# A change to a kernel

A Trainium2 kernel in raw Bass. Each change is traced through the code before it is run; then its result is given, and at the end why.

## The kernel

This version passes the check below. Parts that the changes do not touch are left out, as marked.

~~~python
from collections import namedtuple
from contextlib import ExitStack
import concourse.bass as bass
from concourse import mybir
ALU = mybir.AluOpType
ACT = mybir.ActivationFunctionType
AX_X = mybir.AxisListType.X
F32 = mybir.dt.float32
BF16 = mybir.dt.bfloat16
U32 = mybir.dt.uint32
P = 128
BANK = 512
QUAD = 32
# ... lines 14 to 18 left out
MAGIC = 1.5 * 2 ** 22
TIES_DOWN = 1.0 + 2.0 ** -22
def at_least(eng, sem, value):
    if not isinstance(value, int) or value > 0:
        eng.wait_ge(sem, value)
Job = namedtuple("Job", "name src val mag tot res sc nb gain exponent magic done read")
class Steps:
    def __init__(self, eng, sem):
        self.eng, self.sem, self.count, self.last = eng, sem, 0, None
    def did(self, instruction, signal=None, value=None):
        if signal is None:
            self.count += 1
            signal, value = self.sem, self.count
        instruction.then_inc(signal, 1)
        self.last = signal, value
        return self.last
    def after(self, step=None):
        signal, value = step or self.last
        self.eng.wait_ge(signal, value)
    def restart(self):
        if self.count:
            self.eng.wait_ge(self.sem, self.count)
            self.eng.sem_clear(self.sem)
        self.count, self.last = 0, None
def xattn_fp4_ffn_kernel(nc, x, ctx, mask, wq, bq, wk, bk, wv, bv, wo, bo, w_gate, w_up, w_down, out):
    BATCH, SEQ, D = x.shape
    KEYS = ctx.shape[1]
    INNER = w_gate.shape[0]
    DK = 32
    HEADS = D // DK
    KC = D // P
    IC = INNER // P
    GH = P // DK
    GROUPS = HEADS // GH
    GW = GH * KEYS
    PC = 3
# ... lines 55 to 60 stand in the diff
    CW = INNER // CHUNKS
    HALF = INNER // 2
    SM_SCALE = float(DK) ** -0.5
    HI, LO = 0, 1
    PRODUCTS = [(HI, HI), (HI, LO), (LO, HI)]
    h_fills = [range(c, min(c + 4, IC)) for c in range(0, IC, 4)]
    H_PARTS = [slice(0, 2 * CW), slice(2 * CW, 3 * CW), slice(3 * CW, INNER)]
# ... lines 68 to 75 stand in the diff
        def sem(name):
            return es.enter_context(nc.semaphore(name))
        bank = [es.enter_context(nc.psum_tensor(f"bank{n}", [P, BANK], F32)) for n in range(8)]
        gate_ps = [bank[0], bank[2]]
        up_ps = [bank[1], bank[3]]
        down_ps = bank[4]
        ring = bank[5:8]
        score_ps = [ring[2], bank[1], ring[0], bank[2]]
        h_ps = [ring[1], bank[0], bank[3]]
        wqT = sb("wqT", [P, 2, KC, D], BF16)
        woT = sb("woT", [P, 2, KC, D], BF16)
# ... lines 87 to 93 stand in the diff
        bq3 = sb("bq3", [3 * QUAD, D], BF16)
        bk_col = sb("bk_col", [P, GROUPS])
        bv_col = sb("bv_col", [P, KC])
        bv_rep = sb("bv_rep", [P, 2, KC, P], BF16)
# ... lines 98 to 113 stand in the diff
               (("stats", 6), ("mean_var", 2), ("var_eps", 1), ("rstd", 1), ("shift", 1))] for n in range(2)]
        minus_half = sb("minus_half", [P, 1])
        eps = sb("eps", [P, 1])
# ... lines 117 to 156 stand in the diff
         ln2_stats, ln2_rstd, xn2_ready, xq_exp, xq_magic, xq_ready, xqT_ps, xqT_hi, xqT_lo) = (
             sem(n) for n in (
                 "mask_ready xb_ready ln1_stats ln1_rstd xn_ready xnT_ps xnT_hi xnT_lo q_ps qT_hi qT_lo "
                 "s_ps s_max exp_done p_ready pT_ps pT_hi pT_lo oT_ps oT_hi oT_lo o_ps x1_done x1_kept "
                 "ln2_stats ln2_rstd xn2_ready xq_exp xq_magic xq_ready xqT_ps xqT_hi xqT_lo").split())
        (gu_ps, tanh_done, h_done, hq_exp, ha_relu, ha_whole, ha_sum, ha_ready, hq_magic, hq_ready, hT_ps, hT_hi, hT_lo, down_done, out_ready,
# ... lines 163 to 174 stand in the diff
            return t.rearrange("p (k t) -> p k t", k=KC)
        def blocks(t):
            return t.rearrange("p (b k) -> p b k", k=FP4_BLOCK)
        def spread(sc, row, nb):
            return sc[:, row, 0:nb].unsqueeze(2).to_broadcast([P, nb, FP4_BLOCK])
        def tiles(eng, step):
# ... lines 181 to 185 left out
            step(TILES - 2, TILES - 1, None)
            step(TILES - 1, None, None)
        block = es.enter_context(nc.Block())
        @block.sync
# ... lines 190 to 225 stand in the diff
            def tile_rows(t):
                sp.dma_start(x_in, x_t[bass.ds(t, 1)].rearrange("a p d -> (a p) d")).then_inc(x_loaded, 16)
            def mask_rows(pos):
                sp.dma_start(mask_raw[:], mask_t[bass.ds(pos, 1)].rearrange("a p k -> (a p) k")).then_inc(mask_loaded, 16)
            def tile_and_mask(t, pos):
                tile_waits(t)
# ... lines 232 to 252 stand in the diff
                tile_and_mask(j + (BATCH - 1) * TPB, j)
        @block.gpsimd
# ... lines 255 to 282 stand in the diff
            def rsqrt(n, done, value):
                _, mean_var, var_eps, rstd, shift = ln[n]
                own.did(pool.tensor_tensor(var_eps[:], mean_var[:, 1:2], eps[:], ALU.add))
                own.after()
# ... lines 287 to 290 left out
            def step(f, a, n):
                if n is not None:
                    pool.wait_ge(ln1_stats, n + 1)
                    rsqrt(0, ln1_rstd, n + 1)
                if f is not None:
                    pool.wait_ge(ha_sum, f + 1)
                    own.did(pool.tensor_tensor(ha_total, ha_magic, ha_total, ALU.subtract))
                    own.after()
                    own.did(pool.tensor_tensor(blocks(ha_quant), blocks(ha_total), spread(h_sc[:, 0], 2, HALF // FP4_BLOCK),
                                               ALU.mult), ha_ready, f + 1)
                if a is not None:
                    pool.wait_ge(ln2_stats, a + 1)
                    rsqrt(1, ln2_rstd, a + 1)
                if n is not None:
                    if a is None:
                        pool.wait_ge(prep_lo, len(fills))
                    at_least(pool, x1_done, n)
                    own.did(pool.tensor_tensor(xb, x_in, bo_all[:], ALU.add), xb_ready, n + 1)
                own.restart()
            tiles(pool, step)
        @block.tensor
        def _(pe):
            pe.wait_ge(consts_done, 1)
            waited = set()
            def split_product(dst, left, right, first=True, last=True):
                for n, (i, j) in enumerate(PRODUCTS):
                    ins = pe.matmul(dst, left(i), right(j), start=first and n == 0,
                                    stop=last and n == len(PRODUCTS) - 1)
                return ins
            for n, (kind, what) in enumerate(fills):
                ps = bank[n % 8]
                at_least(pe, prep_lo, n - 7)
                if kind == "weight":
                    which, _, kc = what
                    if which not in waited:
                        waited.add(which)
                        pe.wait_ge(raw_sems[which], 16)
                    for r in range(KC):
                        ins = pe.transpose(ps[:, r * P:(r + 1) * P],
                                           attn_raw[which][:, r, kc * P:(kc + 1) * P], ident[:])
                elif kind == "ctx":
                    if what == 0:
                        pe.wait_ge(ctx_loaded, 16)
                    for b in range(BATCH):
                        ins = pe.transpose(ps[:, b * KEYS:(b + 1) * KEYS],
# ... lines 336 to 357 stand in the diff
                                            kc == 0, kc == KC - 1)
                ins.then_inc(prep_ps, 1)
# ... lines 360 to 384 stand in the diff
                    cols = slice(c * CW, (c + 1) * CW)
                    for kc in range(KC):
                        for i, j in PRODUCTS:
                            for which, ps in ((0, gate_ps[c % 2]), (1, up_ps[c % 2])):
                                ins = pe.matmul(ps[:, 0:CW], xqT[:, i, kc, :], wguT[:, which, j, kc, cols],
                                                start=(kc == 0 and i == j), stop=(kc == KC - 1 and i == LO))
                    ins.then_inc(gu_ps, 1)
                def h_transposes(m):
                    for c, k in enumerate(h_fills[m]):
                        ins = pe.transpose(h_ps[m][:, c * P:(c + 1) * P], hq[:, k * P:(k + 1) * P], ident[:])
                    ins.then_inc(hT_ps, 1)
# ... lines 396 to 401 left out
                if f is not None:
                    pe.wait_ge(xqT_lo, f + 1)
                    if a is not None:
                        pe.wait_ge(exp_done, a * GROUPS + 2)
                    gate_up_chunk(0)
                if a is not None:
                    pe.wait_ge(p_ready, a + 1)
                    flat = probs[:].rearrange("p h k -> p (h k)")
                    for m in range(PC):
                        for u in range(4):
                            g, c = divmod(4 * m + u, PC)
                            col = g * GW + P_OFF[c]
                            ins = pe.transpose(ring[m][0:PW, u * P:(u + 1) * P], flat[:, col:col + PW],
                                               ident[:])
                        ins.then_inc(pT_ps, 1)
                if f is not None:
                    gate_up_chunk(1)
                if a is not None:
                    pe.wait_ge(pT_lo, a * 3 + 3)
# ... lines 421 to 427 stand in the diff
                    pe.wait_ge(xn_ready, n + 1)
                    for kc in range(KC):
                        ins = pe.transpose(ring[1][:, kc * P:(kc + 1) * P], xn[:, kc * P:(kc + 1) * P], ident[:])
                    ins.then_inc(xnT_ps, 1)
                if f is not None:
                    gate_up_chunk(2)
                if a is not None:
                    pe.wait_ge(oT_lo, a + 1)
                    for kc in range(KC):
                        ins = split_product(ring[2][:], lambda s: oT[:, s, kc, :], lambda s: woT[:, s, kc, :],
                                            kc == 0, kc == KC - 1)
                    ins.then_inc(o_ps, 1)
# ... lines 440 to 446 left out
                if n is not None:
# ... lines 448 to 453 left out
                    ins.then_inc(q_ps, 1)
# ... lines 455 to 477 left out
                if a is not None:
                    pe.wait_ge(xq_ready, a + 1)
                    for kc in range(KC):
                        ins = pe.transpose(ring[1][:, kc * P:(kc + 1) * P], xq[:, kc * P:(kc + 1) * P], ident[:])
                    ins.then_inc(xqT_ps, 1)
                if f is not None:
                    down_part(2).then_inc(down_done, 1)
# ... lines 485 to 540 stand in the diff
                    act.activation(tanh_g[:, c % 2, :], gate_ps[c % 2][:, 0:CW], ACT.Tanh, scale=0.5)\
                       .then_inc(tanh_done, 1)
                def h_high(m):
                    act.wait_ge(hT_ps, f * 3 + (m + 1))
                    ks = h_fills[m]
                    act.copy(hT[:, HI, ks.start:ks.stop, :],
                             h_ps[m][:, 0:len(ks) * P].rearrange("p (k n) -> p k n", k=len(ks))).then_inc(hT_hi, 1)
                def exponentials(g):
                    act.wait_ge(s_max, n * GROUPS + (g + 1))
# ... lines 550 to 553 left out
                    ins.then_inc(exp_done, 1)
                if f is not None:
                    at_least(act, out_ready, f)
                    act.copy(x1_cur[:], x1_new[:]).then_inc(x1_kept, 1)
# ... lines 558 to 565 left out
                if a is not None:
                    for m in range(PC):
                        act.wait_ge(pT_ps, a * 3 + (m + 1))
                        act.copy(pT[0:PW, HI, 4 * m:4 * m + 4, :],
                                 ring[m][0:PW, :].rearrange("p (c t) -> p c t", c=4)).then_inc(pT_hi, 1)
# ... lines 571 to 590 left out
                if n is not None:
                    act.wait_ge(mask_loaded, n * 16 + 16)
# ... lines 593 to 595 left out
                if n is not None:
                    act.wait_ge(q_ps, n + 1)
                    act.copy(qT[:, HI], four(ring[0][:])).then_inc(qT_hi, 1)
# ... lines 599 to 609 left out
                if a is not None:
                    act.wait_ge(xqT_ps, a + 1)
                    act.copy(xqT[:, HI], four(ring[1][:])).then_inc(xqT_hi, 1)
# ... lines 613 to 619 left out
        @block.vector
        def _(dve):
# ... lines 622 to 684 stand in the diff
            def top(job):
                step_of(job, dve.tensor_reduce(job.sc[:, 0, 0:job.nb], blocks(job.src), AX_X, ALU.max,
                                               apply_absolute_value=True))
            def scale(job):
# ... lines 689 to 704 left out
            def add(job):
                dve.wait_ge(*job.magic)
                step_of(job, dve.scalar_tensor_tensor(job.tot, job.mag, MAGIC, job.val, ALU.add, ALU.add))
            def subtract(job):
                own.after(marks[job.name])
                step_of(job, dve.scalar_tensor_tensor(job.tot, job.mag, MAGIC, job.tot, ALU.add, ALU.subtract))
            def rescale(job):
                own.after(marks[job.name])
                step_of(job, dve.tensor_tensor(blocks(job.res), blocks(job.tot), spread(job.sc, 2, job.nb), ALU.mult),
                        job.done)
            def h_room_job(name, src, cols, gain, exponent, magic, done, read=()):
# ... lines 716 to 758 stand in the diff
                    ha, hb, hc = (h_room_job(s, h2, H_PARTS[s], 2.0, (hq_exp, f * 3 + (s + 1)), magic, done)
                                  for s, magic, done in ((0, None, None),
# ... lines 761 to 779 left out
                def maximum(g):
                    dve.wait_ge(s_ps, n * GROUPS + (g + 1))
# ... lines 782 to 784 left out
                if n is not None:
                    dve.wait_ge(x_loaded, n * 16 + 16)
# ... lines 787 to 904 left out
def kernel(**inputs):
# ... lines 906 to 911 left out
    for name in _INS:
        a = _np.ascontiguousarray(inputs[name])
        arrays[f"in_{name}_dram"] = a
        args.append(nc.dram_tensor(f"in_{name}_dram", a.shape, _mybir.dt.from_np(a.dtype), kind="ExternalInput").ap())
    for i, (shape, dtype) in enumerate(_OUTS):
        dt = _mybir.dt.from_np(_np.dtype(dtype))
        args.append(nc.dram_tensor(f"out_{i}_dram", shape, dt, kind="ExternalOutput").ap())
# ... lines 919 to 922 left out
~~~

## The check

Each version is built for the chip and then run in the instruction-level simulator with its race detector on. The run must end, and the outputs must be finite and agree with the reference within bounds. A version can fail by a data race, a semaphore race, a deadlock, NaN or inf, wrong values, a read of memory that it has not written, or a refusal by the build. The simulator fills memory that was never written with NaN and refuses most reads of bytes that still belong to an earlier tile. The race detector takes semaphore waits and drains, with what follows from them, as order. Queue order serves between TensorE's matmuls and transposes, except in the row-tile case below; on another engine it does not order a compute instruction's write after an earlier compute instruction's read, whatever the distance. It also counts as data races, when nothing orders them, two engines on one PSUM bank and 32-partition quadrant, reads included; two matmuls from different row tiles of one tiling mode into one bank and quadrant; and two Pool instructions in which different Q7 cores both read or both write the same 16 partitions, the cores being counted from each operand's start partition. A wait on an engine's compute instruction covers its earlier compute instructions. Most reads of SBUF or PSUM bytes last written under another tensor's name are refused, padding included.

## Change 1, to the kernel above

~~~diff
--- before.py
+++ after.py
@@ -55,6 +55,8 @@
     PW = -(-GW // PC)
     P_OFF = [min(c * PW, GW - PW) for c in range(PC)]
     NPC = GROUPS * PC
+    V_BLOCKS = [(c, h, max(c * PW, h * KEYS), min(P_OFF[c] + PW, (h + 1) * KEYS)) for c in range(PC)
+                for h in range(GH) if max(c * PW, h * KEYS) < min(P_OFF[c] + PW, (h + 1) * KEYS)]
     TILES = BATCH * SEQ // P
     TPB = SEQ // P
     CHUNKS = 4
@@ -68,8 +70,8 @@
     x_t = x.rearrange("b (t p) d -> (b t) p d", p=P)
     out_t = out.rearrange("b (t p) d -> (b t) p d", p=P)
     mask_t = mask.rearrange("a b (t p) k -> (a b t) p k", p=P)
-    k_scratch = nc.dram_tensor("k_scratch", [BATCH, P, 2 * GROUPS * GW], BF16, kind="Internal").ap()
-    v_scratch = nc.dram_tensor("v_scratch", [BATCH, PW, 2 * PC * D], BF16, kind="Internal").ap()
+    k_scratch = nc.dram_tensor("k_scratch", [BATCH, P, 2 * GROUPS * KEYS], BF16, kind="Internal").ap()
+    v_scratch = nc.dram_tensor("v_scratch", [BATCH, KEYS, 2 * D], BF16, kind="Internal").ap()
     with ExitStack() as es:
         def sb(name, shape, dt=F32):
             return es.enter_context(nc.sbuf_tensor(name, shape, dt))
@@ -87,7 +89,7 @@
         wguT = sb("wguT", [P, 2, 2, KC, INNER], BF16)
         wdT = sb("wdT", [P, 2, IC, D], BF16)
         k_cur = sb("k_cur", [P, 2, GROUPS, GW], BF16)
-        v_cur = sb("v_cur", [P, 2, PC, D], BF16)
+        v_cur = sb("v_cur", [P, PC, 2, D], BF16)
         ident = sb("ident", [P, P])
         ident_b = sb("ident_b", [P, P], BF16)
         ones_b = sb("ones_b", [3 * QUAD, P], BF16)
@@ -98,16 +100,17 @@
         bo_all = sb("bo_all", [P, D])
         io_room = sb("io_room", [P, 4, D])
         x_in, xb, xn, out_sb = (io_room[:, n, :] for n in range(4))
-        xnT = sb("xnT", [P, 2, KC, P], BF16)
-        qT = sb("qT", [P, 2, GROUPS, P], BF16)
+        t_room = sb("t_room", [P, 4, 2, KC, P], BF16)
+        xnT, qT, oT, xqT = (t_room[:, n] for n in range(4))
         mask_raw = sb("mask_raw", [P, KEYS], mask.dtype)
         mask_b = sb("mask_b", [P, KEYS], BF16)
         neg_max = sb("neg_max", [P, HEADS])
         exp_sum = sb("exp_sum", [P, HEADS])
         inv_sum = sb("inv_sum", [P, HEADS])
         probs = sb("probs", [P, HEADS, KEYS])
-        pT = sb("pT", [P, 2, NPC, P], BF16)
-        oT = sb("oT", [P, 2, KC, P], BF16)
+        ph_room = sb("ph_room", [P, 2 * (NPC + IC) * P], BF16)
+        pT = ph_room[:, 0:2 * NPC * P].rearrange("p (s c t) -> p s c t", s=2, c=NPC)
+        hT = ph_room[:, 2 * NPC * P:].rearrange("p (s k t) -> p s k t", s=2, k=IC)
         x1_new = sb("x1_new", [P, D])
         x1_cur = sb("x1_cur", [P, D])
         ln = [[sb(f"ln{n}_{what}", [P, w]) for what, w in
@@ -117,40 +120,38 @@
         q_room = sb("q_room", [P, 5, D])
         xn2, xv, xm, xs, xq = (q_room[:, n, :] for n in range(5))
         x_sc = sb("x_sc", [P, 4, D // FP4_BLOCK])
-        xqT = sb("xqT", [P, 2, KC, P], BF16)
         tanh_g = sb("tanh_g", [P, 2, CW])
         silu2 = sb("silu2", [P, 2, CW])
         h_room = sb("h_room", [P, 5 * INNER])
         h2, hv, hm, hs, hq = (h_room[:, n * INNER:(n + 1) * INNER] for n in range(5))
         ha_value, ha_magic, ha_total, ha_quant = (t[:, H_PARTS[0]] for t in (hv, hm, hs, hq))
         h_sc = sb("h_sc", [P, 3, 4, HALF // FP4_BLOCK])
-        hT = sb("hT", [P, 2, IC, P], BF16)
         raw = sb("raw", [P, INNER])
-        wkT = wdT[:, :, 0:KC, :]
-        wvT = wdT[:, :, KC:2 * KC, :]
         spare = wguT[:].rearrange("p a b c d -> p (a b c d)")
-        k_room, c_room, v_room = BATCH * 2 * GROUPS * GW, 2 * KC * BATCH * 2 * KEYS, 2 * PC * D
-        k_all = spare[:, 0:k_room].rearrange("p (b s g h k) -> p b s g h k", b=BATCH, s=2, g=GROUPS, h=GH)
-        ctxT = spare[:, k_room:k_room + c_room].rearrange(
-            "p (s c b r k) -> p s c b r k", s=2, c=KC, b=BATCH, r=2)
-        v_st = [spare[:, k_room + c_room + n * v_room:k_room + c_room + (n + 1) * v_room].rearrange(
-            "p (s c d) -> p s c d", s=2, c=PC) for n in range(2)]
-        attn_raw = [h_room[:, n * KC * D:(n + 1) * KC * D].rearrange("p (n k) -> p n k", n=KC) for n in range(3)]
-        attn_raw.append(q_room[:, 0:4, :])
-        b_rows = h_room[0:3 * QUAD, 3 * KC * D:3 * KC * D + D]
-        b_part = h_room[0:3 * QUAD, 3 * KC * D + D:3 * KC * D + D + D // 2].bitcast(BF16)
+        w_size, c_size, k_size, v_size = 2 * KC * D, 2 * KC * BATCH * KEYS, BATCH * 2 * GROUPS * KEYS, BATCH * 2 * D
+        ends = [0]
+        for size in (w_size, w_size, c_size, k_size, v_size, w_size):
+            ends.append(ends[-1] + size)
+        wkT_room, wvT_room, c_room, k_room, v_room, wq_room = (spare[:, a:b] for a, b in zip(ends, ends[1:]))
+        wkT, wvT = (t.rearrange("p (s n k) -> p s n k", s=2, n=KC) for t in (wkT_room, wvT_room))
+        ctxT = c_room.rearrange("p (s c w) -> p s c w", s=2, c=KC)
+        k_all = k_room.rearrange("p (b s g k) -> p b s g k", b=BATCH, s=2, g=GROUPS)
+        v_all = v_room[0:KEYS].rearrange("p (b s d) -> p b s d", b=BATCH, s=2)
+        attn_raw = [t.rearrange("p (n k) -> p n k", n=KC) for t in (
+            q_room[:, 0:4, :].rearrange("p n k -> p (n k)"),
+            t_room[:].rearrange("p a b c d -> p (a b c d)").bitcast(F32),
+            wq_room.bitcast(F32), ph_room[:, 0:w_size].bitcast(F32))]
+        b_rows = x1_new[0:3 * QUAD, :]
+        b_part = x1_cur[0:3 * QUAD, 0:D // 2].bitcast(BF16)
         ctx_raw = io_room[0:KEYS, :, :]
-        block_mask = probs[:].rearrange("p h k -> p (h k)")[0:PW, 0:PC * P].rearrange("p (c d) -> p c d", c=PC)
-        v_masked = [x1_new[0:PW, :], x1_cur[0:PW, :]]
-        assert (h_room.shape[1] >= 3 * KC * D + D + D // 2 and BATCH == 4
-                and k_room + c_room + 2 * v_room <= 4 * KC * INNER)
+        assert BATCH == 4 and ends[-1] <= 4 * KC * INNER
         (wk_loaded, ctx_loaded, wv_loaded, wq_loaded, wo_loaded, bias_loaded, bo_loaded, w_loaded,
          kv_stored, kv_loaded, x_loaded, mask_loaded, out_stored) = (sem(n) for n in (
              "wk_loaded ctx_loaded wv_loaded wq_loaded wo_loaded bias_loaded bo_loaded w_loaded "
              "kv_stored kv_loaded x_loaded mask_loaded out_stored").split())
-        (consts_done, biases_done, prep_ps, prep_hi, prep_lo, v_mul_done,
+        (consts_done, biases_done, prep_ps, prep_hi, prep_lo,
          w_exp, w_magic, w_read, w_quant, w_ps, w_hi, w_lo) = (sem(n) for n in (
-             "consts_done biases_done prep_ps prep_hi prep_lo v_mul_done "
+             "consts_done biases_done prep_ps prep_hi prep_lo "
              "w_exp w_magic w_read w_quant w_ps w_hi w_lo").split())
         (mask_ready, xb_ready, ln1_stats, ln1_rstd, xn_ready, xnT_ps, xnT_hi, xnT_lo, q_ps, qT_hi, qT_lo,
          s_ps, s_max, exp_done, p_ready, pT_ps, pT_hi, pT_lo, oT_ps, oT_hi, oT_lo, o_ps, x1_done, x1_kept,
@@ -163,12 +164,19 @@
          dve_step, pool_step) = (sem(n) for n in (
              "gu_ps tanh_done h_done hq_exp ha_relu ha_whole ha_sum ha_ready hq_magic hq_ready hT_ps hT_hi hT_lo down_done out_ready "
              "dve_step pool_step").split())
-        fills = ([("weight", (0, wkT, kc)) for kc in range(KC)] + [("ctx", kc) for kc in range(KC)]
-                 + [("weight", (1, wvT, kc)) for kc in range(KC)] + [("keys", g) for g in range(GROUPS)]
-                 + [("values", (b, c)) for b in range(BATCH) for c in range(PC)]
-                 + [("weight", (2, wqT, kc)) for kc in range(KC)]
-                 + [("weight", (3, woT, kc)) for kc in range(KC)] + [("bias", None)])
-        first_values = next(n for n, (kind, _) in enumerate(fills) if kind == "values")
+        def weight_fills(which, dst):
+            return [("weight", (which, dst, kc)) for kc in range(KC)]
+        attention_fills = [weight_fills(0, wkT), [("ctx", kc) for kc in range(KC)], weight_fills(1, wvT),
+                           [("keys", g) for g in range(GROUPS)], [("values", b) for b in range(BATCH)],
+                           weight_fills(2, wqT), weight_fills(3, woT), [("bias", None)]]
+        plan = []
+        for i in range(KC):
+            plan += [("quant", i), *attention_fills[2 * i], ("round", i), *attention_fills[2 * i + 1]]
+            plan += [("down", (i, m)) for m in range(len(h_fills))]
+        fills = [entry for entry in plan if entry[0] not in ("quant", "round")]
+        def filled(group):
+            return fills.index(attention_fills[group][-1]) + 1
+        WK, CTX, WV, KEYS_DONE, VALUES_DONE, WQ, WO = (filled(g) for g in range(7))
         fill_scale = [SM_SCALE, 1.0, 1.0, 1.0]
         raw_sems = [wk_loaded, wv_loaded, wq_loaded, wo_loaded]
         def four(t):
@@ -190,36 +198,50 @@
         def _(sp):
             sp.dma_start(attn_raw[0], wk.rearrange("(n p) k -> p n k", p=P)).then_inc(wk_loaded, 16)
             sp.dma_start(ctx_raw, ctx.rearrange("b k d -> k b d")).then_inc(ctx_loaded, 16)
-            sp.dma_start(attn_raw[1], wv.rearrange("(n p) k -> p n k", p=P)).then_inc(wv_loaded, 16)
-            sp.dma_start(bk_col[:], bk.rearrange("(g p) -> p g", p=P), allow_slow_non_contiguous=True).then_inc(bias_loaded, 16)
-            sp.dma_start(bv_col[:], bv.rearrange("(g p) -> p g", p=P), allow_slow_non_contiguous=True).then_inc(bias_loaded, 16)
+            def down_rows(i):
+                at_least(sp, w_read, 2 * i)
+                sp.dma_start(raw[:], w_down[i * P:(i + 1) * P, :]).then_inc(w_loaded, 16)
+            def load_keys_and_values(b):
+                for h in range(GH):
+                    q = slice(h * DK, (h + 1) * DK)
+                    sp.dma_start(k_cur[q, :, :, h * KEYS:(h + 1) * KEYS].rearrange("p s g k -> p (s g) k"),
+                                 k_scratch[bass.ds(b, 1), q].rearrange("a p (n k) -> (a p) n k", k=KEYS))\
+                        .then_inc(kv_loaded, 16)
+                for c, h, first, end in V_BLOCKS:
+                    row = first - P_OFF[c]
+                    sp.dma_start(v_cur[row:row + end - first, c].rearrange("p s (g h d) -> p (s g) h d", h=GH, d=DK)[:, :, h],
+                                 v_scratch[bass.ds(b, 1), first - h * KEYS:end - h * KEYS].rearrange(
+                                     "a k (n h d) -> (a k) n h d", h=GH, d=DK)[:, :, h]).then_inc(kv_loaded, 16)
+            down_rows(0)
             for part in range(3):
                 sp.dma_start(b_rows[QUAD * part:QUAD * part + 1, :],
                              bq.rearrange("(a d) -> a d", a=1)).then_inc(bias_loaded, 16)
+            sp.dma_start(bk_col[:], bk.rearrange("(g p) -> p g", p=P), allow_slow_non_contiguous=True).then_inc(bias_loaded, 16)
+            sp.dma_start(bv_col[:], bv.rearrange("(g p) -> p g", p=P), allow_slow_non_contiguous=True).then_inc(bias_loaded, 16)
+            sp.dma_start(attn_raw[1], wv.rearrange("(n p) k -> p n k", p=P)).then_inc(wv_loaded, 16)
             sp.dma_start(attn_raw[2], wq.rearrange("(n p) k -> p n k", p=P)).then_inc(wq_loaded, 16)
             sp.dma_start(attn_raw[3], wo.rearrange("(n p) k -> p n k", p=P)).then_inc(wo_loaded, 16)
             sp.dma_start(bo_all[:], bo.rearrange("(a d) -> a d", a=1).to_broadcast([P, D])).then_inc(bo_loaded, 16)
-            sp.wait_ge(prep_lo, first_values)
-            for b in range(BATCH):
-                sp.dma_start(k_scratch[b], k_all[:, b].rearrange("p s g h k -> p (s g h k)")).then_inc(kv_stored, 16)
-            for b in range(BATCH):
-                sp.wait_ge(prep_lo, first_values + PC * (b + 1))
-                sp.dma_start(v_scratch[b], v_st[b % 2][0:PW].rearrange("p s c d -> p (s c d)")).then_inc(kv_stored, 16)
-            sp.wait_ge(kv_stored, 16 * 2 * BATCH)
-            sp.dma_start(k_cur[:].rearrange("p s g w -> p (s g w)"), k_scratch[0]).then_inc(kv_loaded, 16)
-            sp.dma_start(v_cur[0:PW].rearrange("p s c d -> p (s c d)"), v_scratch[0]).then_inc(kv_loaded, 16)
+            down_rows(1)
+            down_rows(2)
+            sp.wait_ge(prep_lo, KEYS_DONE)
+            sp.dma_start(k_scratch.rearrange("b p w -> p b w"), k_all.rearrange("p b s g k -> p b (s g k)")).then_inc(kv_stored, 16)
+            down_rows(3)
+            sp.wait_ge(prep_lo, VALUES_DONE)
+            sp.dma_start(v_scratch.rearrange("b p w -> p b w"), v_all.rearrange("p b s d -> p b (s d)")).then_inc(kv_stored, 16)
             def gate_up_rows(i):
-                at_least(sp, w_read, 2 * i)
+                sp.wait_ge(w_read, 2 * i + 2 * KC)
                 sp.dma_start(raw[:, 0:D], w_gate[bass.ds(i * P, P), :]).then_inc(w_loaded, 16)
                 sp.dma_start(raw[:, D:2 * D], w_up[bass.ds(i * P, P), :]).then_inc(w_loaded, 16)
-            def down_rows(i):
-                sp.wait_ge(w_read, 2 * i + 2 * IC)
-                sp.dma_start(raw[:], w_down[bass.ds(i * P, P), :]).then_inc(w_loaded, 16)
             gate_up_rows(0)
+            sp.dma_start(x_in, x_t[0]).then_inc(x_loaded, 16)
+            sp.wait_ge(consts_done, 1)
+            sp.wait_ge(kv_stored, 32)
+            load_keys_and_values(0)
+            sp.wait_ge(kv_loaded, 16 * (GH + len(V_BLOCKS)))
+            sp.dma_start(mask_raw[:], mask_t[0]).then_inc(mask_loaded, 16)
             with sp.Fori(1, IC) as i:
                 gate_up_rows(i)
-            with sp.Fori(0, KC) as i:
-                down_rows(i)
             def tile_waits(t):
                 sp.wait_ge(xn_ready, t)
                 sp.wait_ge(xb_ready, t)
@@ -232,21 +254,14 @@
                 sp.wait_ge(mask_ready, t)
                 tile_rows(t)
                 mask_rows(pos)
-            sp.wait_ge(prep_lo, len(fills))
-            sp.dma_start(x_in, x_t[0]).then_inc(x_loaded, 16)
-            sp.wait_ge(kv_loaded, 32)
-            sp.dma_start(mask_raw[:], mask_t[0]).then_inc(mask_loaded, 16)
             with sp.Fori(0, BATCH - 1) as b:
                 with sp.Fori(1, TPB) as j:
                     tile_and_mask(b * TPB + j, j)
                 tile_waits(b * TPB + TPB)
                 tile_rows(b * TPB + TPB)
                 sp.wait_ge(oT_ps, b * TPB + TPB)
-                sp.dma_start(k_cur[:].rearrange("p s g w -> p (s g w)"),
-                             k_scratch[bass.ds(b + 1, 1)].rearrange("a p w -> (a p) w")).then_inc(kv_loaded, 16)
-                sp.dma_start(v_cur[0:PW].rearrange("p s c d -> p (s c d)"),
-                             v_scratch[bass.ds(b + 1, 1)].rearrange("a p w -> (a p) w")).then_inc(kv_loaded, 16)
-                sp.wait_ge(kv_loaded, b * 32 + 64)
+                load_keys_and_values(b + 1)
+                sp.wait_ge(kv_loaded, (b + 2) * (16 * (GH + len(V_BLOCKS))))
                 sp.wait_ge(mask_ready, b * TPB + TPB)
                 sp.dma_start(mask_raw[:], mask_t[0]).then_inc(mask_loaded, 16)
             with sp.Fori(1, TPB) as j:
@@ -255,28 +270,15 @@
         def _(pool):
             own = Steps(pool, pool_step)
             own.did(pool.memset(ident[:], 0.0))
-            own.did(pool.memset(spare[:, 0:k_room].bitcast(U32), 0))
+            own.did(pool.memset(k_cur[:].rearrange("p s g w -> p (s g w)").bitcast(U32), 0))
+            own.did(pool.memset(v_cur[:].rearrange("p c s d -> p (c s d)").bitcast(U32), 0))
             own.did(pool.memset(bq3[:], 0.0))
             own.did(pool.memset(ones_b[:], 1.0))
             own.did(pool.memset(minus_half[:], -0.5))
             own.did(pool.memset(eps[:], LN_EPS))
-            own.did(pool.memset(block_mask, 1.0))
             own.after()
             own.did(pool.affine_select(out=ident[:], in_=ident[:], compare_op=ALU.not_equal, fill=1.0, base=0,
                                        pattern=[[-1, P]], channel_multiplier=1))
-            for c in range(PC):
-                m = block_mask[:, c, :].rearrange("p (h d) -> p h d", h=GH)
-                own.after()
-                own.did(pool.affine_select(out=m, in_=m, compare_op=ALU.is_ge, fill=0.0, base=P_OFF[c],
-                                           pattern=[[-KEYS, GH], [0, DK]], channel_multiplier=1))
-                own.after()
-                own.did(pool.affine_select(out=m, in_=m, compare_op=ALU.is_ge, fill=0.0, base=KEYS - 1 - P_OFF[c],
-                                           pattern=[[KEYS, GH], [0, DK]], channel_multiplier=-1))
-                if c and P_OFF[c] < c * PW:
-                    own.after()
-                    own.did(pool.affine_select(out=m, in_=m, compare_op=ALU.is_ge, fill=0.0,
-                                               base=P_OFF[c] - c * PW, pattern=[[0, GH], [0, DK]],
-                                               channel_multiplier=1))
             own.after()
             own.did(pool.tensor_copy(ident_b[:], ident[:]), consts_done, 1)
             own.restart()
@@ -336,22 +338,25 @@
                                            ctx_raw[:, b, what * P:(what + 1) * P], ident[0:KEYS, 0:KEYS])
                 elif kind == "keys":
                     if what == 0:
-                        pe.wait_ge(prep_lo, 2 * KC)
+                        pe.wait_ge(prep_lo, CTX)
                     for kc in range(KC):
                         ins = split_product(ps[:, 0:BATCH * KEYS],
                                             lambda s: wkT[:, s, kc, what * P:(what + 1) * P],
-                                            lambda s: ctxT[:, s, kc, :, 0, :], kc == 0, kc == KC - 1)
+                                            lambda s: ctxT[:, s, kc, :], kc == 0, kc == KC - 1)
                 elif kind == "values":
-                    b, c = what
-                    if what == (0, 0):
-                        pe.wait_ge(prep_lo, 3 * KC)
-                    k0 = P_OFF[c] % KEYS
+                    if what == 0:
+                        pe.wait_ge(prep_lo, WV)
                     for kc in range(KC):
-                        ins = split_product(ps[0:PW, :],
-                                            lambda s: ctxT[:, s, kc, b].rearrange("p r k -> p (r k)")[:, k0:k0 + PW],
+                        ins = split_product(ps[0:KEYS, :],
+                                            lambda s: ctxT[:, s, kc, what * KEYS:(what + 1) * KEYS],
                                             lambda s: wvT[:, s, kc, :], kc == 0, kc == KC - 1)
+                elif kind == "down":
+                    i, m = what
+                    pe.wait_ge(w_quant, 2 * i + (1 if m == 0 else 2))
+                    for c, k in enumerate(h_fills[m]):
+                        ins = pe.transpose(ps[:, c * P:(c + 1) * P], hq[:, k * P:(k + 1) * P], ident[:])
                 else:
-                    pe.wait_ge(prep_lo, n)
+                    pe.wait_ge(prep_lo, WO)
                     pe.wait_ge(biases_done, 1)
                     for kc in range(KC):
                         ins = split_product(ps[:], lambda s: bv_rep[:, s, kc, :], lambda s: woT[:, s, kc, :],
@@ -360,25 +365,16 @@
             pe.wait_ge(prep_lo, len(fills))
             def gate_up(i):
                 for half in range(2):
-                    pe.wait_ge(w_quant, 2 * i + half + 1)
+                    pe.wait_ge(w_quant, 2 * i + 2 * KC + half + 1)
                     at_least(pe, w_lo, 2 * i + half - 1)
                     for kc in range(KC):
                         ins = pe.transpose(bank[half][:, kc * P:(kc + 1) * P],
                                            hq[:, half * D + kc * P:half * D + (kc + 1) * P], ident[:])
                     ins.then_inc(w_ps, 1)
-            def down(i):
-                for n, ks in enumerate(h_fills):
-                    pe.wait_ge(w_quant, 2 * i + 2 * IC + (1 if n == 0 else 2))
-                    pe.wait_ge(w_lo, 3 * i + 2 * IC + n - 2)
-                    for c, k in enumerate(ks):
-                        ins = pe.transpose(bank[2 + n][:, c * P:(c + 1) * P], hq[:, k * P:(k + 1) * P], ident[:])
-                    ins.then_inc(w_ps, 1)
             gate_up(0)
             with pe.Fori(1, IC) as i:
                 gate_up(i)
-            with pe.Fori(0, KC) as i:
-                down(i)
-            pe.wait_ge(w_lo, 2 * IC + 3 * KC)
+            pe.wait_ge(w_lo, 2 * IC)
             def step(f, a, n):
                 def gate_up_chunk(c):
                     at_least(pe, h_done, f * CHUNKS + (c - 1))
@@ -421,7 +417,7 @@
                     for g in range(GROUPS):
                         for c in range(PC):
                             ins = split_product(ring[0][:, g * P:(g + 1) * P],
-                                                lambda s: v_cur[0:PW, s, c, g * P:(g + 1) * P],
+                                                lambda s: v_cur[0:PW, c, s, g * P:(g + 1) * P],
                                                 lambda s: pT[0:PW, s, g * PC + c, :], c == 0, c == PC - 1)
                     ins.then_inc(oT_ps, 1)
                 if n is not None:
@@ -485,56 +481,51 @@
             tiles(pe, step)
         @block.scalar
         def _(act):
-            for n, (kind, what) in enumerate(fills):
+            def magic(dst, ready, ready_at, done):
+                act.wait_ge(ready, ready_at)
+                act.activation(dst, dst, ACT.Relu, bias=-MAGIC, scale=MAGIC).then_inc(done, 1)
+            n = 0
+            for kind, what in plan:
+                if kind == "quant":
+                    continue
+                if kind == "round":
+                    for half in range(2):
+                        magic(hm[:, half * HALF:(half + 1) * HALF], w_exp, 2 * what + half + 1, w_magic)
+                    continue
                 ps = bank[n % 8]
-                if kind != "values":
-                    act.wait_ge(prep_ps, n + 1)
+                act.wait_ge(prep_ps, n + 1)
                 if kind == "weight":
                     which, dst, kc = what
-                    act.activation(dst[:, HI, kc, :], ps[:], ACT.Copy, scale=fill_scale[which]).then_inc(prep_hi, 1)
+                    ins = act.activation(dst[:, HI, kc, :], ps[:], ACT.Copy, scale=fill_scale[which])
                 elif kind == "ctx":
-                    act.copy(ctxT[:, HI, what], ps[:, 0:BATCH * KEYS].rearrange("p (b k) -> p b k", b=BATCH)
-                             .unsqueeze(2).to_broadcast([P, BATCH, 2, KEYS])).then_inc(prep_hi, 1)
+                    ins = act.copy(ctxT[:, HI, what], ps[:, 0:BATCH * KEYS])
                 elif kind == "keys":
                     if what == 0:
                         act.wait_ge(biases_done, 1)
-                    for h in range(GH):
-                        q = slice(h * QUAD, (h + 1) * QUAD)
-                        ins = act.activation(k_all[q, :, HI, what, h, :],
-                                             ps[q, 0:BATCH * KEYS].rearrange("p (b k) -> p b k", b=BATCH),
-                                             ACT.Identity, bias=bk_col[q, what:what + 1])
+                    ins = act.activation(k_all[:, :, HI, what, :],
+                                         ps[:, 0:BATCH * KEYS].rearrange("p (b k) -> p b k", b=BATCH),
+                                         ACT.Identity, bias=bk_col[:, what:what + 1])
+                elif kind == "values":
+                    ins = act.copy(v_all[:, what, HI], ps[0:KEYS, :])
+                elif kind == "down":
+                    i, m = what
+                    ks = h_fills[m]
+                    ins = act.copy(wdT[:, HI, ks.start:ks.stop, i * P:(i + 1) * P],
+                                   ps[:, 0:len(ks) * P].rearrange("p (k n) -> p k n", k=len(ks)))
+                if kind != "bias":
                     ins.then_inc(prep_hi, 1)
-                elif kind == "values":
-                    b, c = what
-                    if b >= 2 and c == 0:
-                        act.wait_ge(kv_stored, 16 * (BATCH + b - 1))
-                    act.wait_ge(v_mul_done, b * PC + c + 1)
-                    act.copy(v_st[b % 2][0:PW, HI, c, :], v_masked[(b * PC + c) % 2]).then_inc(prep_hi, 1)
-                else:
-                    pass
-            def magic(dst, ready, ready_at, done):
-                act.wait_ge(ready, ready_at)
-                act.activation(dst, dst, ACT.Relu, bias=-MAGIC, scale=MAGIC).then_inc(done, 1)
+                n += 1
             def gate_up(i):
                 for half in range(2):
-                    magic(hm[:, half * D:(half + 1) * D], w_exp, 2 * i + half + 1, w_magic)
+                    magic(hm[:, half * D:(half + 1) * D], w_exp, 2 * i + 2 * KC + half + 1, w_magic)
                 for half in range(2):
                     act.wait_ge(w_ps, 2 * i + half + 1)
                     act.copy(wguT[:, half, HI, :, bass.ds(i * P, P)],
                              bank[half][:].rearrange("p (k n) -> p k n", k=KC)).then_inc(w_hi, 1)
-            def down(i):
-                for half in range(2):
-                    magic(hm[:, half * HALF:(half + 1) * HALF], w_exp, 2 * i + 2 * IC + half + 1, w_magic)
-                for n, ks in enumerate(h_fills):
-                    act.wait_ge(w_ps, 3 * i + 2 * IC + n + 1)
-                    act.copy(wdT[:, HI, ks.start:ks.stop, bass.ds(i * P, P)],
-                             bank[2 + n][:, 0:len(ks) * P].rearrange("p (k n) -> p k n", k=len(ks))).then_inc(w_hi, 1)
-            act.wait_ge(kv_stored, 16 * 2 * BATCH)
+            act.wait_ge(kv_stored, 32)
             gate_up(0)
             with act.Fori(1, IC) as i:
                 gate_up(i)
-            with act.Fori(0, KC) as i:
-                down(i)
             def step(f, a, n):
                 def tanh_chunk(c):
                     act.wait_ge(gu_ps, f * CHUNKS + (c + 1))
@@ -622,63 +613,21 @@
             own = Steps(dve, dve_step)
             def low(dst, ps, high, signal, value):
                 return own.did(dve.tensor_tensor(dst, ps, high, ALU.subtract), signal, value)
-            dve.wait_ge(bias_loaded, 16 * 5)
-            dve.wait_ge(consts_done, 1)
-            for part in range(3):
-                row = slice(QUAD * part, QUAD * part + 1)
-                for _ in range(part):
-                    own.did(dve.tensor_copy(b_part[row, :], b_rows[row, :]))
-                    own.after()
-                    own.did(dve.tensor_tensor(b_rows[row, :], b_rows[row, :], b_part[row, :], ALU.subtract))
-                    own.after()
-                own.did(dve.tensor_copy(bq3[row, :], b_rows[row, :]))
-            own.did(dve.tensor_scalar(bk_col[:], bk_col[:], SM_SCALE, None, ALU.mult))
-            own.did(dve.tensor_copy(bv_rep[:, HI], bv_col[:].unsqueeze(2).to_broadcast([P, KC, P])))
-            own.after()
-            low(bv_rep[:, LO], bv_col[:].unsqueeze(2).to_broadcast([P, KC, P]), bv_rep[:, HI], biases_done, 1)
-            def values_low(b, c):
-                n = b * PC + c
-                dve.wait_ge(prep_hi, first_values + n + 1)
-                low(v_st[b % 2][0:PW, LO, c, :], v_masked[n % 2], v_st[b % 2][0:PW, HI, c, :], prep_lo, first_values + n + 1)
-            for n, (kind, what) in enumerate(fills):
-                ps = bank[n % 8]
-                if kind not in ("values", "bias"):
-                    dve.wait_ge(prep_hi, n + 1)
-                if kind == "weight":
-                    which, dst, kc = what
-                    own.did(dve.scalar_tensor_tensor(dst[:, LO, kc, :], ps[:], fill_scale[which], dst[:, HI, kc, :],
-                                                     ALU.mult, ALU.subtract), prep_lo, n + 1)
-                elif kind == "ctx":
-                    low(ctxT[:, LO, what], ps[:, 0:BATCH * KEYS].rearrange("p (b k) -> p b k", b=BATCH)
-                        .unsqueeze(2).to_broadcast([P, BATCH, 2, KEYS]), ctxT[:, HI, what], prep_lo, n + 1)
-                elif kind == "keys":
-                    for h in range(GH):
-                        q = slice(h * QUAD, (h + 1) * QUAD)
-                        last = own.did(dve.scalar_tensor_tensor(
-                            k_all[q, :, LO, what, h, :], ps[q, 0:BATCH * KEYS].rearrange("p (b k) -> p b k", b=BATCH),
-                            bk_col[q, what:what + 1], k_all[q, :, HI, what, h, :], ALU.add, ALU.subtract),
-                            *((prep_lo, n + 1) if h == GH - 1 else ()))
-                elif kind == "values":
-                    b, c = what
-                    v = b * PC + c
-                    dve.wait_ge(prep_ps, n + 1)
-                    if v >= 2:
+            def split_biases():
+                dve.wait_ge(bias_loaded, 16 * 5)
+                dve.wait_ge(consts_done, 1)
+                for part in range(3):
+                    row = slice(QUAD * part, QUAD * part + 1)
+                    for _ in range(part):
+                        own.did(dve.tensor_copy(b_part[row, :], b_rows[row, :]))
                         own.after()
-                    if b >= 2 and c == 0:
-                        dve.wait_ge(kv_stored, 16 * (BATCH + b - 1))
-                    own.did(dve.tensor_tensor(
-                        v_masked[v % 2].rearrange("p (g d) -> p g d", g=GROUPS),
-                        ps[0:PW, :].rearrange("p (g d) -> p g d", g=GROUPS),
-                        block_mask[:, c, :].unsqueeze(1).to_broadcast([PW, GROUPS, P]), ALU.mult), v_mul_done, v + 1)
-                    if v:
-                        values_low(*divmod(v - 1, PC))
-                    if v == BATCH * PC - 1:
-                        values_low(b, c)
-                else:
-                    dve.wait_ge(prep_ps, n + 1)
-                    dve.wait_ge(bo_loaded, 16)
-                    own.did(dve.tensor_tensor(bo_all[:], bo_all[:], ps[:], ALU.add), prep_lo, n + 1)
-            own.restart()
+                        own.did(dve.tensor_tensor(b_rows[row, :], b_rows[row, :], b_part[row, :], ALU.subtract))
+                        own.after()
+                    own.did(dve.tensor_copy(bq3[row, :], b_rows[row, :]))
+                own.did(dve.tensor_scalar(bk_col[:], bk_col[:], SM_SCALE, None, ALU.mult))
+                own.did(dve.tensor_copy(bv_rep[:, HI], bv_col[:].unsqueeze(2).to_broadcast([P, KC, P])))
+                own.after()
+                low(bv_rep[:, LO], bv_col[:].unsqueeze(2).to_broadcast([P, KC, P]), bv_rep[:, HI], biases_done, 1)
             marks = {}
             def step_of(job, instruction, signal=()):
                 marks[job.name] = own.did(instruction, *signal)
@@ -716,43 +665,69 @@
                 part = [t[:, cols] for t in (src, hv, hm, hs, hq)]
                 return Job(name, *part, h_sc[:, name], (cols.stop - cols.start) // FP4_BLOCK, gain,
                            exponent, magic, done, read)
-            def weight_rows(i, width, loads_at, before, low_before):
-                dve.wait_ge(w_loaded, loads_at)
-                jobs = [h_room_job(s, raw, slice(s * width, (s + 1) * width), 1.0,
+            def weight_jobs(width, before):
+                return [h_room_job(s, raw, slice(s * width, (s + 1) * width), 1.0,
                                    *((sem, before + (s + 1)) for sem in (w_exp, w_magic, w_quant, w_read)))
                         for s in range(2)]
-                for phase in (top, scale, inverse, divide, power):
+            def phases(jobs, *steps):
+                for step in steps:
                     for job in jobs:
-                        phase(job)
-                low_before()
-                for phase in (add, subtract, rescale):
-                    for job in jobs:
-                        phase(job)
-                own.restart()
+                        step(job)
+            n = 0
+            for kind, what in plan:
+                if kind == "quant":
+                    dve.wait_ge(w_loaded, 16 * (what + 1))
+                    phases(weight_jobs(HALF, 2 * what), top, scale, inverse, divide, power)
+                    continue
+                if kind == "round":
+                    phases(weight_jobs(HALF, 2 * what), add, subtract, rescale)
+                    continue
+                if kind == "keys" and what == 0:
+                    split_biases()
+                ps = bank[n % 8]
+                if kind != "bias":
+                    dve.wait_ge(prep_hi, n + 1)
+                if kind == "weight":
+                    which, dst, kc = what
+                    own.did(dve.scalar_tensor_tensor(dst[:, LO, kc, :], ps[:], fill_scale[which], dst[:, HI, kc, :],
+                                                     ALU.mult, ALU.subtract), prep_lo, n + 1)
+                elif kind == "ctx":
+                    low(ctxT[:, LO, what], ps[:, 0:BATCH * KEYS], ctxT[:, HI, what], prep_lo, n + 1)
+                elif kind == "keys":
+                    own.did(dve.scalar_tensor_tensor(
+                        k_all[:, :, LO, what, :], ps[:, 0:BATCH * KEYS].rearrange("p (b k) -> p b k", b=BATCH),
+                        bk_col[:, what:what + 1], k_all[:, :, HI, what, :], ALU.add, ALU.subtract), prep_lo, n + 1)
+                elif kind == "values":
+                    low(v_all[:, what, LO], ps[0:KEYS, :], v_all[:, what, HI], prep_lo, n + 1)
+                elif kind == "down":
+                    i, m = what
+                    ks, cols = h_fills[m], slice(i * P, (i + 1) * P)
+                    low(wdT[:, LO, ks.start:ks.stop, cols],
+                        ps[:, 0:len(ks) * P].rearrange("p (k n) -> p k n", k=len(ks)),
+                        wdT[:, HI, ks.start:ks.stop, cols], prep_lo, n + 1)
+                else:
+                    dve.wait_ge(prep_ps, n + 1)
+                    dve.wait_ge(bo_loaded, 16)
+                    own.did(dve.tensor_tensor(bo_all[:], bo_all[:], ps[:], ALU.add), prep_lo, n + 1)
+                n += 1
+            own.restart()
             def gate_up_low(i):
                 for half in range(2):
                     dve.wait_ge(w_hi, 2 * i + half + 1)
                     cols = bass.ds(i * P, P)
                     low(wguT[:, half, LO, :, cols], bank[half][:].rearrange("p (k n) -> p k n", k=KC),
                         wguT[:, half, HI, :, cols], w_lo, 2 * i + half + 1)
-            def down_low(i):
-                for n, ks in enumerate(h_fills):
-                    dve.wait_ge(w_hi, 3 * i + 2 * IC + n + 1)
-                    cols = bass.ds(i * P, P)
-                    low(wdT[:, LO, ks.start:ks.stop, cols],
-                        bank[2 + n][:, 0:len(ks) * P].rearrange("p (k n) -> p k n", k=len(ks)),
-                        wdT[:, HI, ks.start:ks.stop, cols], w_lo, 3 * i + 2 * IC + n + 1)
             def gate_up(i, low_before):
-                weight_rows(i, D, 32 * i + 32, 2 * i, low_before)
-            def down(i, low_before):
-                weight_rows(i, HALF, 16 * i + 32 * IC + 16, 2 * i + 2 * IC, low_before)
+                dve.wait_ge(w_loaded, 32 * i + 16 * KC + 32)
+                jobs = weight_jobs(D, 2 * i + 2 * KC)
+                phases(jobs, top, scale, inverse, divide, power)
+                low_before()
+                phases(jobs, add, subtract, rescale)
+                own.restart()
             gate_up(0, lambda: None)
             with dve.Fori(1, IC) as i:
                 gate_up(i, lambda: gate_up_low(i - 1))
-            down(0, lambda: gate_up_low(IC - 1))
-            with dve.Fori(1, KC) as i:
-                down(i, lambda: down_low(i - 1))
-            down_low(KC - 1)
+            gate_up_low(IC - 1)
             own.restart()
             def step(f, a, n):
                 if f is not None:
~~~

### Trace

1. The hunks, in order.
- V_BLOCKS is added: (chunk, head, first key, end key).
- `k_scratch` and `v_scratch` shrink to unmasked widths; `v_cur` becomes [P, PC, 2, D].
- xnT, qT, oT and xqT become views of `t_room`; pT and hT become views of `ph_room`.
- wkT, wvT, ctxT, k_all, v_all and the raw wq move into `spare` (wguT). Raw wk, wv and wo move to q_room, t_room and ph_room. b_rows and b_part move to x1_new and x1_cur.
- `v_mul_done` goes. `fills` is derived from `plan`, which mixes quant, round and down entries with the attention fills.
- SP: the DMAs are reordered, and K and V are loaded in blocks, touching w_loaded, w_read, kv_stored and kv_loaded.
- Pool: memsets of k_cur and v_cur replace the block mask.
- PE, ACT, DVE: down rows join the fill loop (prep_ps, prep_hi, prep_lo, banks n % 8); the later `Fori` for down is removed.

2. Sizes. `split_product(ring[2][:], ...)` against D-wide weights gives D = 512, so KC = 4, GH = 4 and GROUPS = 4. Three h_fills mean IC is 9 to 12. w_size is 2*4*512 = 4096 bf16, or 2048 fp32, which is KC*D. t_room holds 4*2*4*128 = 4096 bf16, an exact fit. ph_room holds 2*(12+IC)*128, at least 5376, so 4096 fits. The assertion bounds `spare`. KEYS is not printed.

3. Does the block load leave v_cur or k_cur unwritten anywhere? Pool memsets both in full, then increments `consts_done`. SP issues `sp.wait_ge(consts_done, 1)` and `sp.wait_ge(kv_stored, 32)` before `load_keys_and_values(0)`, so the zeros precede the blocks. With KEYS = 77 as a trial: GW = 308, PW = 103, P_OFF = [0, 103, 205]. V_BLOCKS is (0,0,0,77), (0,1,77,103), (1,1,103,154), (1,2,154,206), (2,2,206,231), (2,3,231,308). The duplicate row 205 stays zero in chunk 2, since first is at least c*PW. Each batch adds 16*(4+6) = 160 to kv_loaded, and the waits ask 160, then (b+2)*160: 320, 480, 640. Those are full totals with nothing of the next batch in flight. This closes.

4. Does the reused memory order its old readers first? x_in overlays ctx_raw; SP has passed `prep_lo >= KEYS_DONE`, which follows the PE ctx transposes. For wguT, ACT waits `kv_stored` 32, and its first copy waits `w_ps`, which PE raises after `prep_lo >= len(fills)`. Both the stores and the fill readers would be finished. Closed.

5. Does SP block the loads it must supply? down_rows(1) waits w_read 2 and down_rows(2) waits w_read 4, both from rows quantised before the KEYS fills. Then come KEYS_DONE, down_rows(3) at w_read 6, and VALUES_DONE. Row 2 is loaded before KEYS_DONE is awaited, so quant 2 can go ahead. No cycle here. The line that raises `w_read` is left out; any place in quant or round gives the same answer.

6. The down rows' per-row `own.restart()` is gone. Can quant i+1 overwrite h_sc while rescale i still reads? PE waits `w_quant` 2i+1 and 2i+2 for down(i, m), ACT waits that prep_ps, and DVE waits that prep_hi before quant i+1. The chain covers rescale i and the PE reads of hq, provided the prep_hi counts are right. That count is followed next.

7. Fill numbering from `plan`:
- i = 0: WK 0-3, ctx 4-7, down 8-10.
- i = 1: WV 11-14, keys 15-18, down 19-21.
- i = 2: values 22-25, WQ 26-29, down 30-32.
- i = 3: WO 33-36, bias 37, down 38-40.

So len(fills) = 41, and the bias is no longer the last fill: three down fills follow it.

8. Increments of prep_hi on ACT: `if kind != "bias": ins.then_inc(prep_hi, 1)`. First trips: fill 0 brings 1, fill 1 brings 2. Middle trip: fill 22 brings 23. After fill 36 the value is 37. Fill 37 (bias) runs `act.wait_ge(prep_ps, n + 1)`, matches no branch, gives no increment and still does `n += 1`. Then fill 38 brings 38, fill 39 brings 39, fill 40 brings 40. That is the highest value.

9. Waits on DVE: `if kind != "bias": dve.wait_ge(prep_hi, n + 1)`, with n also counted through the bias. Fill 0 asks 1 and fill 36 asks 37, both met. Fill 37 skips the wait and increments prep_lo to 38. Fill 38 asks 39, which ACT gives only after fill 39. Fill 39 asks 40, given after fill 40. Fill 40 asks 41, and no increment remains.

10. Could another instruction raise prep_hi? The printed ACT fill loop is complete and is its only incrementer; the later ACT phase uses `w_hi`. Could ACT stall before 40? PE fills 38-40 need `w_quant` 7 and 8, which DVE raises in round 3 ahead of the bias. Their bank waits ask prep_lo 31 to 33, all raised earlier. So ACT does reach 40.

11. Consequence: DVE stands at prep_hi >= 41, so prep_lo ends at 40. PE stands at `pe.wait_ge(prep_lo, len(fills))`, which asks 41. ACT waits in gate_up(0) for w_exp 9, which DVE must give. SP stands at gate_up_rows(1) on `w_read` 10. Nothing moves again.

12. Does something fail sooner? The new DMA shapes merge cleanly: `(s g)` in k_cur has strides GROUPS*GW and GW, and in v_cur D and 128. bk_col is scaled before `biases_done`, which ACT awaits before the first keys fill. DVE's read of bk_col follows through prep_hi. For b_part, each rewrite has `own.after()` before it. Bank reuse holds through `at_least(pe, prep_lo, n - 7)`. Late prep_hi targets on fills 38 and 39 only over-wait, so they create no race.

13. The forecast ranks the off-by-one in prep_hi first: it depends on no timing, since the wait for 41 exceeds the total of 40 on every schedule. The layout and reuse changes traced closed. A hang at the end of the preparation phase is expected.

Verdict before the run: it deadlocks (chance of passing: 3 in 100).

### Result

The version deadlocked.

~~~text
DeadlockException: Deadlock detected!
simulate(): machine quiescent with 14 timeline(s) still parked — deadlock:
  The program has branches, so an instruction said to be still to come may never run.
  Core 0: DVE is stuck at I-2622 (TensorTensor, kernel.py:615): prep_hi (Sem116) is 40 and must be >= 41. Everything found on this core that adds to it has run; ACT I-2007 (TensorCopy, kernel.py:513) is the last in program order.
  Core 0: PE is stuck at I-632 (EventSemaphore, just before kernel.py:371): prep_lo (Sem117) is 40 and must be >= 41. DVE I-
~~~

## Trying a fix

Steps 8 to 11 found it: DVE's `prep_hi` 40 against 41 is fill 40's wait, and PE's `prep_lo` 40 against 41 follows; the message is cut there. Waits after the bias must ask one less. No other printed wait names `prep_hi`.

~~~diff
--- before.py
+++ after.py
@@ -687,5 +687,5 @@
                 ps = bank[n % 8]
                 if kind != "bias":
-                    dve.wait_ge(prep_hi, n + 1)
+                    dve.wait_ge(prep_hi, n + 1 - (n > fills.index(("bias", None))))
                 if kind == "weight":
                     which, dst, kc = what
~~~

Fills 0 to 36 still ask 1 to 37; fills 38 to 40 now ask 38 to 40, exactly what ACT's copies of those fills bring. `prep_lo` then reaches 41 and PE, ACT and SP move on. The last wait still follows PE's final read of `hq`. The risk is a second fault in gate_up or the tile loop, which the first run never reached; their printed counts agree, so a pass is likely. Chance of passing: 86 in 100.

The patched version passed the check.

The pass confirms the count, not the chip, on which the patched version was not run. The patch cures the fault, adds no order and gives up no part of the change. "must ask one less" is too strong: one `prep_hi` increment from ACT at the bias would also serve. "never reached" is false of ACT, which already stood in gate_up(0); the tile loop's counts rest partly on left-out lines.

## Why change 1 failed

A wait for at least a count passes only when the semaphore's value has reached that count; code and message both show it. Before the change the bias gave no `prep_hi` either, but it was the last fill, so no later wait counted it.

A chip would hang as well (not run): the Trainium skill's page on debugging hangs lists unsatisfiable semaphore waits as a cause.

The trace in hindsight. The forecast before the first run was right, and steps 7 to 9 decided it. Step 11 also named PE's wait, which the message prints. Step 1 says loosely that ctxT and k_all move into `spare`, where both already lay at other offsets. Step 3 rested on a trial KEYS of 77, which is not printed, and step 5 on a left-out line that raises `w_read`. The result settles that ACT did reach 40, as step 10 argued. The patched version keeps the new layouts, block loads and order of fills and passed the same check, which answers the space and memory-reuse doubts of steps 2 to 6 for the simulator only.

To carry over. When a list of fills is reordered, check any kind that advances the counter without signalling the semaphore: waits of the form `n + 1` on that semaphore hold only while none of them comes after such an entry.
